# A change to a kernel

A Trainium2 kernel in raw Bass. Each change is traced through the code before it is run; then its result is given, and at the end why.

## The inputs

The reference program's inputs, by name, type and shape:

~~~text
x: float32 [16, 256, 256]
ctx_1024: float32 [16, 120, 256]
L0_attn_qkv_w: float32 [256, 768]
L0_attn_qkv_b: float32 [768]
L0_attn_gate_w: float32 [256, 256]
L0_attn_gate_b: float32 [256]
L0_attn_ln_g: float32 [256]
L0_attn_ln_b: float32 [256]
L0_xattn_Wq: float32 [256, 256]
L0_xattn_bq: float32 [256]
L0_xattn_Wk: float32 [256, 256]
L0_xattn_bk: float32 [256]
L0_xattn_Wv: float32 [256, 256]
L0_xattn_bv: float32 [256]
L0_xattn_Wo: float32 [256, 256]
L0_xattn_bo: float32 [256]
L0_ffn_gate_w: float32 [8, 256]
L0_ffn_w1: float32 [8, 256, 256]
L0_ffn_w2: float32 [8, 256, 256]
L0_ffn_w3: float32 [8, 256, 256]
L0_ffn_w1s: float32 [1, 256, 256]
L0_ffn_w2s: float32 [1, 256, 256]
L0_ffn_w3s: float32 [1, 256, 256]
~~~

## The kernel

This version passes the check below. Parts that the changes do not touch are left out, as marked.

~~~python
from contextlib import ExitStack
import concourse.bass as bass
from concourse import mybir
P = 128
ALU = mybir.AluOpType
ACT = mybir.ActivationFunctionType
AX = mybir.AxisListType
F32 = mybir.dt.float32
BF16 = mybir.dt.bfloat16
I32 = mybir.dt.int32
U32 = mybir.dt.uint32
LN_EPS = 1e-5
# ... lines 13 to 38 left out
):
    B, T, D = x.shape
    S = ctx_mem.shape[1]
    E = w13.shape[0]
    HEADS = 16
    HD = D // HEADS
    KC = D // P
    TT = T // P
    NT = B * TT
    HC = P // HD
    QH = HC // 2
    UNITS = TT * KC * 2
# ... lines 51 to 54 left out
    PR = 4
    rows_in = nc.dram_tensor("rows_in", (IDLE_ROW + P, D), F32, kind="Internal").ap()
    rows_out = nc.dram_tensor("rows_out", (EXPERT_TILES * P, D), F32, kind="Internal").ap()
    with ExitStack() as ctx:
        def sb(name, shape, dt=F32):
            return ctx.enter_context(nc.sbuf_tensor(name, shape, dt))
        def sem(name):
            return ctx.enter_context(nc.semaphore(name))
        banks = [ctx.enter_context(nc.psum_tensor(f"bank{i}", [P, 512], F32)) for i in range(8)]
        A, BB, C, DD, EE, FF, GG, HH = banks
        def half(bank):
            return bank[:].rearrange("p (a n) -> p a n", a=2)
        wqkv_sb = sb("wqkv_sb", [P, KC, 3 * D])
        wg_sb = sb("wg_sb", [P, KC, D])
        wq_sb = sb("wq_sb", [P, KC, D])
        wk_sb = sb("wk_sb", [P, KC, D])
        wv_sb = sb("wv_sb", [P, KC, D])
        wo_sb = sb("wo_sb", [P, KC, D])
        router_sb = sb("router_sb", [P, KC, E])
# ... lines 74 to 80 stand in the diff
        ident = sb("ident", [P, P])
        causal3 = sb("causal3", [P, 3, P])
        before = sb("before", [P, P], BF16)
        ones_b = sb("ones_b", [P, P], BF16)
        head_mask = sb("head_mask", [P, HC])
        pair_ones = sb("pair_ones", [S, 2, 2 * HD])
# ... lines 87 to 90 left out
        x3n_t = sb("x3n_t", [P, KC, B * T])
# ... lines 92 to 94 left out
        mv1 = sb("mv1", [P, TT, 2])
        var1 = sb("var1", [P, TT])
        rstd1 = sb("rstd1", [P, TT])
        z1 = sb("z1", [P, TT, D])
        xn_t = sb("xn_t", [P, KC, T])
        th = sb("th", [P, KC, T])
        gate = sb("gate", [P, KC, T])
        kg = sb("kg", [P, KC, T])
        kg1 = sb("kg1", [P, KC, T])
        ek = sb("ek", [P, KC, T])
        eq = sb("eq", [P, KC, T])
        q1 = sb("q1", [P, KC, T])
        q_t, k_t = q1, kg1
        v_ext = sb("v_ext", [P, TT, D + 1])
        at = sb("at", [P, 3, P])
        den = sb("den", [P, TT])
        rden = sb("rden", [P, TT])
        ctx_sb = sb("ctx_sb", [S, D])
        ctx_t = sb("ctx_t", [P, KC, S])
        k2 = sb("k2", [P, KC, S])
        k_blk = sb("k_blk", [P, KC, HC, S])
# ... lines 116 to 120 left out
        z2 = sb("z2", [P, TT, D])
        z2_t = sb("z2_t", [P, KC, T])
        q2_t = sb("q2_t", [P, KC, T])
        mx = sb("mx", [P, 2, QH])
        pr = sb("pr", [P, PR, QH, S])
        p_full = sb("p_full", [P, HEADS, T])
# ... lines 127 to 129 left out
        o_t = sb("o_t", [P, KC, T])
# ... lines 131 to 134 left out
        z3 = sb("z3", [P, TT, D])
        lg_t = sb("lg_t", [E, T])
        lg = sb("lg", [P, TT, E])
# ... lines 138 to 146 left out
        pick_b = sb("pick_b", [P, TT, E], BF16)
        base = sb("base", [P, E])
        posx = sb("posx", [P, TT, E])
# ... lines 150 to 183 left out
        cols_ready, const, zeroed = sem("cols_ready"), sem("const"), sem("zeroed")
        stats1_s, mv1_s, var1_s, rstd1_s, z1_s, z1t_p, xnt_s = (
            sem(n) for n in ("stats1_s", "mv1_s", "var1_s", "rstd1_s", "z1_s", "z1t_p", "xnt_s"))
        gate_p, k_p, q_p, v_p, sc_p, av_p = (sem(n) for n in ("gate_p", "k_p", "q_p", "v_p", "sc_p", "av_p"))
        th_s, gate_s, kg_s, kg1_s, ek_s, q1_s, qt_s, kt_s, v_s, at_s, den_s, rden_s, x2_s = (
            sem(n) for n in ("th_s", "gate_s", "kg_s", "kg1_s", "ek_s", "q1_s", "qt_s", "kt_s", "v_s", "at_s", "den_s",
                             "rden_s", "x2_s"))
        ctxt_p, k2_p, v2_p, z2t_p, q2_p, s_p, pt_p, o_p, den2_p, y_p = (
            sem(n) for n in ("ctxt_p", "k2_p", "v2_p", "z2t_p", "q2_p", "s_p", "pt_p", "o_p", "den2_p", "y_p"))
        ctxt_s, k2_s, kblk_s, vpad_s, stats2_s, mv2_s, var2_s, rstd2_s, z2_s, z2t_s, q2t_s = (
            sem(n) for n in ("ctxt_s", "k2_s", "kblk_s", "vpad_s", "stats2_s", "mv2_s", "var2_s", "rstd2_s", "z2_s",
                             "z2t_s", "q2t_s"))
        max_s, sub_s, exp_s, pt_s, rec_s, ot_s, xb_s, x3_s = (
            sem(n) for n in ("max_s", "sub_s", "exp_s", "pt_s", "rec_s", "ot_s", "xb_s", "x3_s"))
        stats3_s, mv3_s, var3_s, rstd3_s, z3_s, z3t_p, x3t_s, lgt_p, lgt_s, lg_p, lg_s = (
            sem(n) for n in ("stats3_s", "mv3_s", "var3_s", "rstd3_s", "z3_s", "z3t_p", "x3t_s", "lgt_p", "lgt_s",
                             "lg_p", "lg_s"))
        top_s, topi_s, topf_s, diff_s, ediff_s, esum_s, erec_s, score_s, pick_s, pickb_s, rank_p = (
            sem(n) for n in ("top_s", "topi_s", "topf_s", "diff_s", "ediff_s", "esum_s", "erec_s", "score_s", "pick_s",
                             "pickb_s", "rank_p"))
        posx_s, base_s, posm_s, posf_s, pos_s, xs_s, scattered = (
# ... lines 205 to 208 left out
        shared_in, w2_in = sem("shared_in"), sem("w2_in")
# ... lines 210 to 226 left out
        def after(eng, s, count):
            if not isinstance(count, int) or count > 0:
                eng.wait_ge(s, count)
        def apart(eng):
            eng.nop(nofuse=True)
        @block.sync
        def _(sp):
            sp.dma_start(x_all[:, 0:TT, :], x_v[0]).then_inc(x_in, 16)
            sp.dma_start(ctx_sb[:], ctx_mem[0]).then_inc(ctx_in, 16)
            for dst, src in weights:
                sp.dma_start(dst[:], src.rearrange("(c p) n -> p c n", p=P)).then_inc(w_in, 16)
            with sp.Fori(1, B) as b:
                sp.wait_ge(x_in, 16 * b)
                sp.dma_start(x_all[:, bass.ds(b * TT, TT), :], x_v[bass.ds(b, 1)].squeeze(0)).then_inc(x_in, 16)
                sp.wait_ge(ctxt_p, b)
                sp.dma_start(ctx_sb[:], ctx_mem[bass.ds(b, 1)].squeeze(0)).then_inc(ctx_in, 16)
            sp.wait_ge(den2_p, B)
            sp.dma_start(w2_sb, w2.rearrange("e (c p) n -> p e c n", p=P)).then_inc(w2_in, 16)
            sp.wait_ge(s_p, UNITS * B)
            for dst, src in shared_weights:
                sp.dma_start(dst, src.rearrange("(c p) n -> p c n", p=P)).then_inc(shared_in, 16)
            sp.wait_ge(scattered, 16 * B * TT * TOP_K)
            sp.wait_ge(padded, 16 * E)
            sp.wait_ge(idle_in, 16)
            sp.wait_ge(tab_s, 1)
            def load_tile(n, s):
                row = nc.sync.value_load(tab_r[0:1, bass.ds(n, 1)], min_val=0, max_val=IDLE_ROW)
                after(sp, xet_p, n - 1)
                sp.dma_start(xe[:, s, :], rows_in[bass.ds(row, P), :]).then_inc(xe_in[s], 16)
# ... lines 256 to 260 left out
            with sp.Fori(0, B) as b:
                sp.wait_ge(fin_s, b + 1)
                sp.dma_start(out_v[bass.ds(b, 1)].squeeze(0), fin).then_inc(fin_out, 16)
            sp.wait_ge(fin_out, 16 * B)
        @block.scalar
        def _(act):
            for i, v in enumerate(vectors):
                with nc.allow_non_contiguous_dma(reason="channels onto partitions, once"):
                    act.dma_start(cols[:, i, :], v.rearrange("(c p) -> p c", p=P)).then_inc(cols_in, 16)
            for dst, v in rows:
# ... lines 271 to 277 stand in the diff
                for c in range(KC):
                    i = act.activation(xn_t[:, c, :], half(A)[:, c, :], ACT.Identity,
                                       bias=cols[:, B_, c:c + 1], scale=cols[:, G_, c:c + 1])
# ... lines 281 to 298 stand in the diff
                after(act, kt_s, b)
                act.activation(ek[:], kg[:], ACT.Exp).then_inc(ek_s, 1)
# ... lines 301 to 338 stand in the diff
                for j in range(TT):
                    for k in range(TOP_K):
                        i = act.activation(xs[:, j, k, :], z3[:, j, :], ACT.Copy, scale=score[:, j, k:k + 1])
                i.then_inc(xs_s, 1)
            def router_exp(b):
                act.wait_ge(diff_s, b + 1)
                after(act, score_s, b)
                act.activation(ediff[:], diff[:], ACT.Exp).then_inc(ediff_s, 1)
# ... lines 347 to 376 stand in the diff
            with act.Fori(3, B - 1) as i:
                turn(i, True, True, True, True)
            turn(B - 1, True, True, True, False)
            turn(B, False, True, True, False)
            turn(B + 1, False, False, True, False)
            def tile_copy_x(n, s):
                act.wait_ge(xet_p, n + 1)
                after(act, h_p, n - 1)
                act.copy(xe_t[:, s], (A, BB)[s][:, 0:D].rearrange("p (c t) -> p c t", c=KC)).then_inc(xet_s, 1)
            def tile_tanh(n, s):
                act.wait_ge(h_p, n + 1)
                after(act, eu_s, n - 1)
                act.activation(eth[:, s, :], (C, DD)[s][:, 0:D], ACT.Tanh, scale=0.5).then_inc(eth_s, 1)
            def tile_copy_h(n, s):
                act.wait_ge(eht_p, n + 1)
                after(act, ey_p, n - 1)
                act.copy(eh_t[:, s], (EE, FF)[s][:, 0:D].rearrange("p (c t) -> p c t", c=KC)).then_inc(eht_s, 1)
# ... lines 394 to 418 left out
        def _(pool):
# ... lines 420 to 434 left out
            g.memset(v_ext[:, :, D:D + 1], 1.0).then_inc(zeroed, 1)
# ... lines 436 to 445 left out
            g.affine_select(out=head_mask[:], in_=head_mask[:], compare_op=ALU.is_ge, fill=0.0, base=0,
                            pattern=[[-HD, HC]], channel_multiplier=1).then_inc(zeroed, 1)
            pool.wait_ge(zeroed, 2)
            g.affine_select(out=head_mask[:], in_=head_mask[:], compare_op=ALU.is_ge, fill=0.0, base=HD - 1,
                            pattern=[[HD, HC]], channel_multiplier=-1).then_inc(const, 1)
# ... lines 451 to 456 stand in the diff
            def rstd(b, mv, mv_s, var, var_s, out_, out_s, twice, readers):
                pool.wait_ge(mv_s, b + 1)
                apart(pool)
                scale, offset = (1.0 + LN_EPS, LN_EPS * LN_EPS) if twice else (1.0, LN_EPS)
                g.tensor_scalar(var[:], mv[:, :, 1], scale, offset, ALU.mult, ALU.add).then_inc(var_s, 1)
# ... lines 462 to 480 stand in the diff
                x2 = x_all[:, bass.ds(b * TT, TT), :]
                g.tensor_tensor(x2, x2,
                                bo_row[:].rearrange("p (a d) -> p a d", a=1).to_broadcast([P, TT, D]),
                                ALU.add).then_inc(xb_s, 1)
            def scatter(b):
                pool.wait_ge(xs_s, b + 1)
                pool.wait_ge(pos_s, b + 1)
                apart(pool)
                for j in range(TT):
                    for k in range(TOP_K):
                        g.indirect_dma_start(
                            out=rows_in[:], out_offset=bass.IndirectOffsetOnAxis(ap=pos_cur[:, j, k:k + 1], axis=0),
# ... lines 493 to 512 stand in the diff
            with pool.Fori(3, B - 1) as i:
                turn(i, True, True, True, True)
            turn(B - 1, True, True, True, False)
            turn(B, False, True, True, False)
            turn(B + 1, False, False, True, False)
# ... lines 518 to 521 left out
            def store_tile(n, s):
                pool.wait_ge(ey_s, n + 1)
                after(pool, ey_out, 16 * n)
                g.dma_start(rows_out[bass.ds(n * P, P), :], ey[:, s, :]).then_inc(ey_out, 16)
# ... lines 526 to 532 left out
            def gather(b):
# ... lines 534 to 549 left out
                g.tensor_tensor(sum2, sum1, x_all[:, bass.ds(b * TT, TT), :], ALU.add).then_inc(sum2_s, 1)
# ... lines 551 to 554 left out
        def _(pe):
            def project(bank, w, c0, src, n=T):
                for m in range(KC):
                    for c in range(KC):
                        i = pe.matmul(half(bank)[:, m, 0:n], w[:, c, c0 + m * P:c0 + (m + 1) * P], src[:, c, 0:n],
                                      start=(c == 0), stop=(c == KC - 1))
                return i
            def project_rows(bank, src, w, c0):
                for j in range(TT):
                    for c in range(KC):
                        i = pe.matmul(half(bank)[:, j, :], src[:, c, j * P:(j + 1) * P], w[:, c, c0:c0 + D],
                                      start=(c == 0), stop=(c == KC - 1))
                return i
            def turn_tiles(bank, src):
                for j in range(TT):
                    for c in range(KC):
                        i = pe.transpose(half(bank)[:, c, j * P:(j + 1) * P], src[:, j, c * P:(c + 1) * P], ident[:])
# ... lines 572 to 597 stand in the diff
                        i = pe.matmul(BB[:, o0 * P:o0 * P + n], k_t[:, c, s0 * P:(s0 + 1) * P], q_t[:, c, t0 * P:T],
                                      start=(c == 0), stop=(c == KC - 1))
                i.then_inc(sc_p, 1)
            def values(b):
                pe.wait_ge(at_s, b + 1)
# ... lines 603 to 648 stand in the diff
                i.then_inc(pt_p, 1)
# ... lines 650 to 657 stand in the diff
                                pair = c * 4 + s
                                lhs = v_pad[:, pair, e, :] if w is None else w[:, e, :]
                                i = pe.matmul(half(bank)[s * 32:(s + 1) * 32, c, :], lhs, p_t[:, 2 * pair + e, :],
                                              start=(e == 0), stop=(e == 1), skip_group_check=True)
# ... lines 662 to 732 stand in the diff
            for i in range(3):
                turn(i, True, i >= 1, i >= 2, True)
            with pe.Fori(3, B - 1) as i:
# ... lines 736 to 742 left out
            pe.wait_ge(base_s, B)
            pe.wait_ge(x3_s, B)
# ... lines 745 to 810 left out
        def _(dve):
# ... lines 812 to 828 left out
            def moments1(b):
                dve.wait_ge(x_in, 16 * (b + 1))
                moments(b, stats1, stats1_s, mv1, mv1_s, z1_s)
            def norm1(b):
                after(dve, z1t_p, b)
                normalise(b, z1, mv1, rstd1, rstd1_s, z1_s)
            def k_gated(b):
                dve.wait_ge(k_p, b + 1)
# ... lines 837 to 843 stand in the diff
                dve.wait_ge(kg_s, b + 1)
                after(dve, sc_p, b)
                apart(dve)
                dve.tensor_scalar(kg1[:], kg[:], 1.0, None, ALU.add).then_inc(kg1_s, 1)
            def q_elu(b):
                dve.wait_ge(q1_s, b + 1)
                dve.scalar_tensor_tensor(out=q_t[:], in0=eq[:], scalar=1.0, in1=q1[:], op0=ALU.min,
                                         op1=ALU.max).then_inc(qt_s, 1)
            def k_elu(b):
                dve.wait_ge(ek_s, b + 1)
                dve.wait_ge(kg1_s, b + 1)
                dve.scalar_tensor_tensor(out=k_t[:], in0=ek[:], scalar=1.0, in1=kg1[:], op0=ALU.min,
                                         op1=ALU.max).then_inc(kt_s, 1)
# ... lines 857 to 863 stand in the diff
                dve.wait_ge(sc_p, b + 1)
                after(dve, av_p, b)
                dve.tensor_tensor(at[:].rearrange("p a n -> p (a n)"), BB[:, 0:3 * P],
# ... lines 867 to 879 stand in the diff
                i.then_inc(x2_s, 1)
            def moments2(b):
                dve.wait_ge(x2_s, b + 1)
                moments(b, stats2, stats2_s, mv2, mv2_s, z2_s)
            def norm2(b):
                after(dve, z2t_p, b)
                normalise(b, z2, mv2, rstd2, rstd2_s, z2_s)
# ... lines 887 to 893 stand in the diff
                                          ALU.add)
                i.then_inc(vpad_s, 1)
            def soft_shift(b, u):
                bank = (EE, FF)[u % 2][:, 0:QH * S].rearrange("p (h s) -> p h s", h=QH)
# ... lines 898 to 922 stand in the diff
            def norm3(b):
                after(dve, z3t_p, b)
                after(dve, xs_s, b)
                normalise(b, z3, mv3, rstd3, rstd3_s, z3_s)
# ... lines 927 to 936 stand in the diff
                    i = dve.max(top[:, j, :], lg[:, j, :])
                i.then_inc(top_s, 1)
                dve.wait_ge(top_s, b + 1)
                apart(dve)
# ... lines 941 to 945 left out
                dve.tensor_tensor(diff[:, :, E:E + TOP_K], top[:, :, 0:TOP_K],
                                  top[:, :, 0:1].to_broadcast([P, TT, TOP_K]), ALU.subtract).then_inc(diff_s, 1)
# ... lines 948 to 957 left out
                dve.tensor_tensor(pick_b[:], pick[:, :, 0, :], pick[:, :, 1, :], ALU.add).then_inc(pickb_s, 1)
            def score_rows(b):
                dve.wait_ge(ediff_s, b + 1)
                dve.tensor_reduce(esum[:], ediff[:, :, 0:E], AX.X, ALU.add).then_inc(esum_s, 1)
                dve.wait_ge(esum_s, b + 1)
                dve.reciprocal(erec[:], esum[:]).then_inc(erec_s, 1)
                dve.wait_ge(erec_s, b + 1)
                after(dve, xs_s, b)
                dve.tensor_tensor(score[:], ediff[:, :, E:E + TOP_K],
                                  erec[:].rearrange("p (j a) -> p j a", a=1).to_broadcast([P, TT, TOP_K]),
# ... lines 968 to 978 stand in the diff
                dve.wait_ge(posm_s, b + 1)
                pos_b = pos_f[:, bass.ds(b * TT, TT), :]
                dve.tensor_reduce(pos_b, posm[:], AX.X, ALU.add).then_inc(posf_s, 1)
                dve.wait_ge(posf_s, b + 1)
                after(dve, scattered, 16 * TT * TOP_K * b)
                apart(dve)
                dve.tensor_copy(pos_cur[:], pos_b).then_inc(pos_s, 1)
# ... lines 986 to 1027 stand in the diff
            dve.wait_ge(base0_s, 1)
            moments1(0)
            norm1(0)
# ... lines 1031 to 1037 left out
            dve.wait_ge(base_s, B)
            dve.tensor_scalar(pad_i[:], base[:], iota_p[:, 0:1], None, ALU.add).then_inc(padi_s, 1)
            dve.tensor_tensor(cnt[:], base[:], ebase[:], ALU.subtract).then_inc(tab_step, 1)
            dve.wait_ge(tab_step, 1)
            dve.tensor_scalar(tiles_i[:], cnt[:], 1.0 / P, 0.5 - 0.5 / P, ALU.mult, ALU.add).then_inc(tab_step, 1)
# ... lines 1043 to 1083 left out
            def tile_silu(n, s):
                bank = (C, DD)[s]
# ... lines 1086 to 1160 left out
~~~

## The check

Each version is built for the chip and then run in the instruction-level simulator with its race detector on. The run must end, and the outputs must be finite and agree with the reference within bounds. A version can fail by a data race, a semaphore race, a deadlock, NaN or inf, wrong values, a read of memory that it has not written, or a refusal by the build. The simulator fills memory that was never written with NaN and refuses most reads of bytes that still belong to an earlier tile.

## Change 1, to the kernel above

~~~diff
--- before.py
+++ after.py
@@ -74,7 +74,7 @@
         w13_sb = sb("w13_sb", [P, E, KC, 2 * D])
         cols = sb("cols", [P, 8, KC])
         G_, B_, BQ, BK, BG, BQ2, BK2 = range(7)
-        cols2 = sb("cols2", [P, 3, KC])
+        cols2 = sb("cols2", [P, 4, KC])
         bv_row = sb("bv_row", [P, D])
         bv2_row = sb("bv2_row", [P, D])
         bo_row = sb("bo_row", [P, D])
@@ -271,7 +271,7 @@
                 act.dma_start(dst[:], v.rearrange("(a d) -> a d", a=1).to_broadcast([P, D])).then_inc(cols_in, 16)
             act.dma_start(w13_sb[:], w13.rearrange("e (c p) n -> p e c n", p=P)).then_inc(exp_w_in, 16)
             act.wait_ge(cols_in, N_COLS)
-            act.wait_ge(cols_ready, 3)
+            act.wait_ge(cols_ready, 4)
             def norm_t(b):
                 act.wait_ge(z1t_p, b + 1)
                 after(act, v_p, b)
@@ -281,18 +281,20 @@
                 i.then_inc(xnt_s, 1)
             def gate_tanh(b):
                 act.wait_ge(gate_p, b + 1)
-                after(act, gate_s, b)
-                for c in range(KC):
-                    i = act.activation(th[:, c, :], half(BB)[:, c, :], ACT.Tanh, bias=cols2[:, 1, c:c + 1], scale=0.5)
+                for c in range(KC):
+                    i = act.activation(th[:, c, :], half(A)[:, c, :], ACT.Tanh, bias=cols2[:, 1, c:c + 1], scale=0.5)
                 i.then_inc(th_s, 1)
+                act.wait_ge(th_s, b + 1)
+                after(act, kg_s, b)
+                act.activation(gate[:], th[:], ACT.Identity, bias=cols2[:, 3, 0:1], scale=0.5).then_inc(gate_s, 1)
             def q_exp(b):
                 act.wait_ge(q_p, b + 1)
                 after(act, qt_s, b)
                 after(act, sc_p, b)
                 for c in range(KC):
-                    act.activation(eq[:, c, :], half(DD)[:, c, :], ACT.Exp, bias=cols[:, BQ, c:c + 1])
-                for c in range(KC):
-                    i = act.activation(q1[:, c, :], half(DD)[:, c, :], ACT.Identity, bias=cols2[:, 0, c:c + 1])
+                    act.activation(eq[:, c, :], half(A)[:, c, :], ACT.Exp, bias=cols[:, BQ, c:c + 1])
+                for c in range(KC):
+                    i = act.activation(q1[:, c, :], half(A)[:, c, :], ACT.Identity, bias=cols2[:, 0, c:c + 1])
                 i.then_inc(q1_s, 1)
             def k_exp(b):
                 act.wait_ge(kg_s, b + 1)
@@ -301,38 +303,38 @@
             def ctx_copy(b):
                 act.wait_ge(ctxt_p, b + 1)
                 after(act, v2_p, b)
-                act.copy(ctx_t[:].rearrange("p c s -> p (c s)"), C[:, 0:KC * S]).then_inc(ctxt_s, 1)
+                act.copy(ctx_t[:].rearrange("p c s -> p (c s)"), A[:, 0:KC * S]).then_inc(ctxt_s, 1)
             def k2_bias(b):
                 act.wait_ge(k2_p, b + 1)
-                after(act, kblk_s, b)
-                for c in range(KC):
-                    i = act.activation(k2[:, c, :], half(DD)[:, c, 0:S], ACT.Identity, bias=cols[:, BK2, c:c + 1])
+                after(act, kblk_s, KC * b)
+                for c in range(KC):
+                    i = act.activation(k2[:, c, :], half(BB)[:, c, 0:S], ACT.Identity, bias=cols[:, BK2, c:c + 1])
                 i.then_inc(k2_s, 1)
             def z2_copy(b):
                 act.wait_ge(z2t_p, b + 1)
                 after(act, q2_p, b)
-                act.copy(z2_t[:], half(GG)).then_inc(z2t_s, 1)
+                act.copy(z2_t[:], half(BB)).then_inc(z2t_s, 1)
             def q2_scale(b):
                 act.wait_ge(q2_p, b + 1)
                 after(act, s_p, UNITS * b)
                 for c in range(KC):
-                    i = act.activation(q2_t[:, c, :], half(HH)[:, c, :], ACT.Identity, bias=cols2[:, 2, c:c + 1],
+                    i = act.activation(q2_t[:, c, :], half(DD)[:, c, :], ACT.Identity, bias=cols2[:, 2, c:c + 1],
                                        scale=SCALE)
                 i.then_inc(q2t_s, 1)
             def soft_exp(b, u):
                 act.wait_ge(sub_s, UNITS * b + u + 1)
                 act.activation(pr[:, u % PR], pr[:, u % PR], ACT.Exp).then_inc(exp_s, 1)
             def p_copy(b, u):
-                j, h0 = u // 4, (u % 4) * QH
+                j, h0 = (u // 2) % 2, (u // 4) * HC + (u % 2) * QH
                 act.wait_ge(pt_p, UNITS * b + u + 1)
                 if u == 0:
-                    after(act, den2_p, b)
+                    after(act, o_p, b)
                 bank = (GG, HH)[u % 2]
                 act.copy(p_t[:, h0:h0 + QH, j * P:(j + 1) * P],
                          bank[0:S, :].rearrange("s (h t) -> s h t", h=QH)).then_inc(pt_s, 1)
             def x3_copy(b):
                 act.wait_ge(z3t_p, b + 1)
-                act.copy(x3n_t[:, :, bass.ds(b * T, T)], half(EE)).then_inc(x3t_s, 1)
+                act.copy(x3n_t[:, :, bass.ds(b * T, T)], half(C)).then_inc(x3t_s, 1)
             def scale_rows(b):
                 act.wait_ge(score_s, b + 1)
                 after(act, scattered, 16 * TT * TOP_K * b)
@@ -347,30 +349,34 @@
             def turn(i, has1, has2, has3, more1):
                 j, l = i - 1, i - 2
                 if has1:
-                    gate_tanh(i)
-                    q_exp(i)
-                    k_exp(i)
-                if has2:
-                    z2_copy(j)
-                if has3:
-                    x3_copy(l)
-                if has2:
-                    q2_scale(j)
-                for u in range(UNITS + 2):
+                    ctx_copy(i)
+                for u in range(UNITS + 1):
                     if has2 and u < UNITS:
                         soft_exp(j, u)
-                    if has3 and u == 2:
-                        router_exp(l)
-                    if has2 and u >= 2:
-                        p_copy(j, u - 2)
+                    if has1 and u == 0:
+                        gate_tanh(i)
+                    if has1 and u == 1:
+                        k2_bias(i)
+                    if has1 and u == 3:
+                        q_exp(i)
                     if has3 and u == 5:
-                        scale_rows(l)
-                    if has1 and u == 7:
-                        ctx_copy(i)
-                    if has1 and u == 8:
-                        k2_bias(i)
-                if more1:
-                    norm_t(i + 1)
+                        x3_copy(l)
+                    if has2 and 1 <= u < UNITS:
+                        p_copy(j, u - 1)
+                    if has1 and u == 1:
+                        k_exp(i)
+                    if more1 and u == 6:
+                        norm_t(i + 1)
+                if has1:
+                    z2_copy(i)
+                if has3:
+                    router_exp(l)
+                if has2:
+                    p_copy(j, UNITS - 1)
+                if has1:
+                    q2_scale(i)
+                if has3:
+                    scale_rows(l)
             norm_t(0)
             for i in range(3):
                 turn(i, True, i >= 1, i >= 2, True)
@@ -451,6 +457,7 @@
             pool.wait_ge(const, 1)
             g.dma_start(rows_in[IDLE_ROW:IDLE_ROW + P, :], zeros[:]).then_inc(idle_in, 16)
             pool.wait_ge(cols_in, N_COLS)
+            g.memset(cols2[:, 3, :], 0.5).then_inc(cols_ready, 1)
             g.tensor_scalar(cols2[:, 0, :], cols[:, BQ, :], 1.0, None, ALU.add).then_inc(cols_ready, 1)
             g.tensor_scalar(cols2[:, 1, :], cols[:, BG, :], 0.5, None, ALU.mult).then_inc(cols_ready, 1)
             g.tensor_scalar(cols2[:, 2, :], cols[:, BQ2, :], SCALE, None, ALU.mult).then_inc(cols_ready, 1)
@@ -462,19 +469,12 @@
                 pool.wait_ge(var_s, b + 1)
                 after(pool, readers, b)
                 g.tensor_tensor(out_[:], var[:], minus_half[:], ALU.pow).then_inc(out_s, 1)
-            def gate_affine(b):
-                pool.wait_ge(th_s, b + 1)
-                after(pool, kg_s, b)
-                apart(pool)
-                g.tensor_scalar(gate[:], th[:], 0.5, 0.5, ALU.mult, ALU.add).then_inc(gate_s, 1)
-            def k_blocks(b):
+            def k_blocks(b, c):
                 pool.wait_ge(k2_s, b + 1)
-                after(pool, s_p, UNITS * b)
-                for c in range(KC):
-                    i = g.tensor_tensor(k_blk[:, c], k2[:, c:c + 1, :].to_broadcast([P, HC, S]),
-                                        head_mask[:].rearrange("p (h a) -> p h a", a=1).to_broadcast([P, HC, S]),
-                                        ALU.mult)
-                i.then_inc(kblk_s, 1)
+                after(pool, s_p, UNITS * b - UNITS // KC * (KC - 1 - c))
+                g.tensor_tensor(k_blk[:, c], k2[:, c:c + 1, :].to_broadcast([P, HC, S]),
+                                head_mask[:].rearrange("p (h a) -> p h a", a=1).to_broadcast([P, HC, S]),
+                                ALU.mult).then_inc(kblk_s, 1)
             def residual_bias(b):
                 pool.wait_ge(x2_s, b + 1)
                 pool.wait_ge(z2_s, b + 1)
@@ -493,20 +493,18 @@
                             in_=xs[:, j, k, :], in_offset=None).then_inc(scattered, 16)
             def turn(i, has1, has2, has3, more1):
                 j, l = i - 1, i - 2
+                if more1:
+                    rstd(i + 1, mv1, mv1_s, var1, var1_s, rstd1, rstd1_s, True, z1_s)
+                if has2:
+                    residual_bias(j)
                 if has3:
                     rstd(l, mv3, mv3_s, var3, var3_s, rstd3, rstd3_s, False, z3_s)
                 if has1:
-                    gate_affine(i)
-                if has2:
-                    residual_bias(j)
-                if has1:
+                    k_blocks(i, 0)
                     rstd(i, mv2, mv2_s, var2, var2_s, rstd2, rstd2_s, False, z2_s)
-                if more1:
-                    rstd(i + 1, mv1, mv1_s, var1, var1_s, rstd1, rstd1_s, True, z1_s)
+                    k_blocks(i, 1)
                 if has3:
                     scatter(l)
-                if has1:
-                    k_blocks(i)
             rstd(0, mv1, mv1_s, var1, var1_s, rstd1, rstd1_s, True, z1_s)
             for i in range(3):
                 turn(i, True, i >= 1, i >= 2, True)
@@ -572,26 +570,28 @@
                 return i
             def z1_turn(b):
                 pe.wait_ge(z1_s, b + 1)
-                after(pe, v_s, b)
-                if not isinstance(b, int) or b >= 3:
-                    pe.wait_ge(base_s, b - 2)
+                after(pe, x2_s, b)
                 turn_tiles(A, z1).then_inc(z1t_p, 1)
             def gate_proj(b):
                 pe.wait_ge(xnt_s, b + 1)
-                after(pe, at_s, b)
-                project(BB, wg_sb, 0, xn_t).then_inc(gate_p, 1)
+                pe.wait_ge(ctxt_s, b + 1)
+                project(A, wg_sb, 0, xn_t).then_inc(gate_p, 1)
             def k_proj(b):
-                after(pe, vpad_s, b)
-                project(C, wqkv_sb, D, xn_t).then_inc(k_p, 1)
+                if not isinstance(b, int) or b >= 2:
+                    pe.wait_ge(rec_s, b - 1)
+                elif b == 1:
+                    pe.wait_ge(q2t_s, 1)
+                project(DD, wqkv_sb, D, xn_t).then_inc(k_p, 1)
             def q_proj(b):
-                after(pe, k2_s, b)
-                project(DD, wqkv_sb, 0, xn_t).then_inc(q_p, 1)
+                pe.wait_ge(th_s, b + 1)
+                project(A, wqkv_sb, 0, xn_t).then_inc(q_p, 1)
             def v_proj(b):
-                project_rows(A, xn_t, wqkv_sb, 2 * D).then_inc(v_p, 1)
+                pe.wait_ge(k2_s, b + 1)
+                project_rows(BB, xn_t, wqkv_sb, 2 * D).then_inc(v_p, 1)
             def scores(b):
                 pe.wait_ge(kt_s, b + 1)
                 pe.wait_ge(qt_s, b + 1)
-                pe.wait_ge(th_s, b + 1)
+                pe.wait_ge(v_s, b + 1)
                 for s0, t0, o0 in ((0, 0, 0), (1, 1, 2)):
                     n = T - t0 * P
                     for c in range(KC):
@@ -603,46 +603,44 @@
                 pe.wait_ge(v_s, b + 1)
                 pe.wait_ge(kg_s, b + 1)
                 pe.wait_ge(q1_s, b + 1)
-                pe.matmul(C[:, 0:D + 1], at[:, 0, :], v_ext[:, 0, :], start=True, stop=True)
-                pe.matmul(DD[:, 0:D + 1], at[:, 1, :], v_ext[:, 0, :], start=True, stop=False)
-                pe.matmul(DD[:, 0:D + 1], at[:, 2, :], v_ext[:, 1, :], start=False, stop=True).then_inc(av_p, 1)
+                pe.matmul(DD[:, 0:D + 1], at[:, 0, :], v_ext[:, 0, :], start=True, stop=True)
+                pe.matmul(A[:, 0:D + 1], at[:, 1, :], v_ext[:, 0, :], start=True, stop=False)
+                pe.matmul(A[:, 0:D + 1], at[:, 2, :], v_ext[:, 1, :], start=False, stop=True).then_inc(av_p, 1)
             def ctx_turn(b):
                 pe.wait_ge(ctx_in, 16 * (b + 1))
-                pe.wait_ge(x2_s, b + 1)
-                for c in range(KC):
-                    i = pe.transpose(C[:, c * S:(c + 1) * S], ctx_sb[:, c * P:(c + 1) * P], ident[0:S, 0:S])
+                pe.wait_ge(xnt_s, b + 1)
+                for c in range(KC):
+                    i = pe.transpose(A[:, c * S:(c + 1) * S], ctx_sb[:, c * P:(c + 1) * P], ident[0:S, 0:S])
                 i.then_inc(ctxt_p, 1)
             def k2_proj(b):
                 pe.wait_ge(ctxt_s, b + 1)
-                project(DD, wk_sb, 0, ctx_t, S).then_inc(k2_p, 1)
+                after(pe, vpad_s, b)
+                project(BB, wk_sb, 0, ctx_t, S).then_inc(k2_p, 1)
             def v2_proj(b):
-                for c in range(KC):
-                    i = pe.matmul(C[0:S, 0:D], ctx_t[:, c, :], wv_sb[:, c, :], start=(c == 0), stop=(c == KC - 1))
+                pe.wait_ge(z2t_s, b + 1)
+                for c in range(KC):
+                    i = pe.matmul(BB[0:S, 0:D], ctx_t[:, c, :], wv_sb[:, c, :], start=(c == 0), stop=(c == KC - 1))
                 i.then_inc(v2_p, 1)
             def z2_turn(b):
                 pe.wait_ge(z2_s, b + 1)
-                after(pe, x3_s, b)
-                turn_tiles(GG, z2).then_inc(z2t_p, 1)
+                pe.wait_ge(at_s, b + 1)
+                turn_tiles(BB, z2).then_inc(z2t_p, 1)
             def q2_proj(b):
                 pe.wait_ge(z2t_s, b + 1)
-                after(pe, pt_s, UNITS * b)
-                project(HH, wq_sb, 0, z2_t).then_inc(q2_p, 1)
+                pe.wait_ge(x2_s, b + 1)
+                project(DD, wq_sb, 0, z2_t).then_inc(q2_p, 1)
             def head_scores(b, u):
-                j, c, h0 = u // 4, (u // 2) % 2, (u % 2) * QH
+                c, j, h0 = u // 4, (u // 2) % 2, (u % 2) * QH
                 if u == 0:
                     pe.wait_ge(q2t_s, b + 1)
-                    pe.wait_ge(kblk_s, b + 1)
-                    after(pe, x3t_s, b)
-                if u == 1:
-                    after(pe, lgt_s, b)
-                if u >= 2:
-                    pe.wait_ge(sub_s, UNITS * b + u - 1)
+                if u % 4 == 0:
+                    pe.wait_ge(kblk_s, KC * b + c + 1)
+                after(pe, sub_s, UNITS * b + u - 1)
                 pe.matmul((EE, FF)[u % 2][:, 0:QH * S], q2_t[:, c, j * P:(j + 1) * P],
                           k_blk[:, c, h0:h0 + QH, :], start=True, stop=True).then_inc(s_p, 1)
             def p_turn(b, u):
                 pe.wait_ge(exp_s, UNITS * b + u + 1)
-                if u >= 2:
-                    pe.wait_ge(pt_s, UNITS * b + u - 1)
+                after(pe, pt_s, UNITS * b + u - 1)
                 bank = (GG, HH)[u % 2]
                 for h in range(QH):
                     i = pe.transpose(bank[0:S, h * P:(h + 1) * P], pr[:, u % PR, h, :], ident[:])
@@ -650,8 +648,11 @@
             def head_values(b):
                 pe.wait_ge(vpad_s, b + 1)
                 pe.wait_ge(pt_s, UNITS * (b + 1))
-                pe.wait_ge(sub_s, UNITS * (b + 1))
-                for bank, w, done in ((EE, None, o_p), (FF, pair_ones, den2_p)):
+                if not isinstance(b, int) or b + 2 <= B:
+                    pe.wait_ge(q2t_s, b + 2 if not isinstance(b, int) else min(b + 2, B))
+                for bank, w, done in ((DD, pair_ones, den2_p), (C, None, o_p)):
+                    if w is None:
+                        after(pe, base_s, b)
                     for c in range(KC):
                         for e in range(2):
                             for s in range(4):
@@ -662,71 +663,75 @@
                     i.then_inc(done, 1)
             def out_proj(b):
                 pe.wait_ge(ot_s, b + 1)
-                project_rows(GG, o_t, wo_sb, 0).then_inc(y_p, 1)
+                project_rows(C, o_t, wo_sb, 0).then_inc(y_p, 1)
             def z3_turn(b):
                 pe.wait_ge(z3_s, b + 1)
-                pe.wait_ge(ot_s, b + 1)
-                turn_tiles(EE, z3).then_inc(z3t_p, 1)
+                turn_tiles(C, z3).then_inc(z3t_p, 1)
             def logits_t(b):
                 pe.wait_ge(x3t_s, b + 1)
                 for c in range(KC):
-                    i = pe.matmul(FF[0:E, 0:T], router_sb[:, c, :], x3n_t[:, c, bass.ds(b * T, T)],
+                    i = pe.matmul(C[0:E, 0:T], router_sb[:, c, :], x3n_t[:, c, bass.ds(b * T, T)],
                                   start=(c == 0), stop=(c == KC - 1))
                 i.then_inc(lgt_p, 1)
-            def logits(b, with1):
+            def logits(b):
                 pe.wait_ge(lgt_s, b + 1)
-                if with1:
-                    pe.wait_ge(v_s, b + 3)
                 apart(pe)
                 for j in range(TT):
-                    i = pe.transpose(A[:, j * E:(j + 1) * E], lg_t[:, j * P:(j + 1) * P], ident[0:E, 0:E])
+                    i = pe.transpose(C[:, j * E:(j + 1) * E], lg_t[:, j * P:(j + 1) * P], ident[0:E, 0:E])
                 i.then_inc(lg_p, 1)
             def ranks(b):
                 pe.wait_ge(pickb_s, b + 1)
                 pe.wait_ge(lg_s, b + 1)
-                pe.matmul(A[:, 0:E], before[:], pick_b[:, 0, :], start=True, stop=True)
-                pe.matmul(A[:, E:2 * E], before[:], pick_b[:, 1, :], start=True, stop=False)
-                pe.matmul(A[:, E:2 * E], ones_b[:], pick_b[:, 0, :], start=False, stop=True)
-                pe.matmul(A[:, 2 * E:3 * E], ones_b[:], pick_b[:, 0, :], start=True, stop=False)
-                pe.matmul(A[:, 2 * E:3 * E], ones_b[:], pick_b[:, 1, :], start=False, stop=True).then_inc(rank_p, 1)
+                pe.matmul(C[:, 0:E], before[:], pick_b[:, 0, :], start=True, stop=True)
+                pe.matmul(C[:, E:2 * E], before[:], pick_b[:, 1, :], start=True, stop=False)
+                pe.matmul(C[:, E:2 * E], ones_b[:], pick_b[:, 0, :], start=False, stop=True)
+                pe.matmul(C[:, 2 * E:3 * E], ones_b[:], pick_b[:, 0, :], start=True, stop=False)
+                pe.matmul(C[:, 2 * E:3 * E], ones_b[:], pick_b[:, 1, :], start=False, stop=True).then_inc(rank_p, 1)
             def turn(i, has1, has2, has3, more1):
                 j, l = i - 1, i - 2
+                if has2:
+                    v2_proj(j)
                 if has1:
-                    gate_proj(i)
-                    k_proj(i)
-                    q_proj(i)
-                    v_proj(i)
-                if has2:
-                    z2_turn(j)
+                    ctx_turn(i)
                 if has3:
-                    z3_turn(l)
-                if has2:
-                    q2_proj(j)
-                if has3:
-                    logits_t(l)
-                for u in range(UNITS + 2):
+                    head_values(l)
+                for u in range(UNITS + 1):
                     if has2 and u < UNITS:
                         head_scores(j, u)
                     if has1 and u == 0:
+                        gate_proj(i)
+                    if has1 and u == 1:
+                        k2_proj(i)
+                    if has3 and u == 5:
+                        z3_turn(l)
+                    if has1 and u == 3:
+                        q_proj(i)
+                    if has2 and 1 <= u < UNITS:
+                        p_turn(j, u - 1)
+                    if has1 and u == 1:
+                        k_proj(i)
+                    if has3 and u == 2:
+                        out_proj(l)
+                    if has1 and u == 3:
+                        v_proj(i)
+                    if has1 and u == 4:
                         scores(i)
-                    if has3 and u == 1:
-                        logits(l, has1)
-                    if has1 and u == 3:
+                    if has1 and u == 5:
                         values(i)
-                    if has3 and u == 5:
-                        ranks(l)
-                    if has2 and u >= 2:
-                        p_turn(j, u - 2)
-                    if has1 and u == 7:
-                        ctx_turn(i)
-                    if has1 and u == 8:
-                        k2_proj(i)
-                        v2_proj(i)
-                if more1:
-                    z1_turn(i + 1)
+                    if has3 and u == 6:
+                        logits_t(l)
+                    if more1 and u == 6:
+                        z1_turn(i + 1)
+                if has3:
+                    logits(l)
+                if has1:
+                    z2_turn(i)
                 if has2:
-                    head_values(j)
-                    out_proj(j)
+                    p_turn(j, UNITS - 1)
+                if has1:
+                    q2_proj(i)
+                if has3:
+                    ranks(l)
             pe.wait_ge(const, 1)
             pe.wait_ge(w_in, 16 * len(weights))
             z1_turn(0)
@@ -837,7 +842,7 @@
                 dve.wait_ge(gate_s, b + 1)
                 after(dve, ek_s, b)
                 for c in range(KC):
-                    i = dve.scalar_tensor_tensor(out=kg[:, c, :], in0=half(C)[:, c, :], scalar=cols[:, BK, c:c + 1],
+                    i = dve.scalar_tensor_tensor(out=kg[:, c, :], in0=half(DD)[:, c, :], scalar=cols[:, BK, c:c + 1],
                                                  in1=gate[:, c, :], op0=ALU.add, op1=ALU.mult)
                 i.then_inc(kg_s, 1)
             def k_plus(b):
@@ -857,7 +862,7 @@
             def v_bias(b):
                 dve.wait_ge(v_p, b + 1)
                 after(dve, av_p, b)
-                dve.tensor_tensor(v_ext[:, :, 0:D], half(A),
+                dve.tensor_tensor(v_ext[:, :, 0:D], half(BB),
                                   bv_row[:].rearrange("p (a d) -> p a d", a=1).to_broadcast([P, TT, D]),
                                   ALU.add).then_inc(v_s, 1)
             def mask(b):
@@ -867,13 +872,13 @@
                                   causal3[:].rearrange("p a n -> p (a n)"), ALU.mult).then_inc(at_s, 1)
             def residual1(b):
                 dve.wait_ge(av_p, b + 1)
-                for j, bank in enumerate((C, DD)):
+                for j, bank in enumerate((DD, A)):
                     i = dve.tensor_scalar(den[:, j:j + 1], bank[:, D:D + 1], DEN_EPS, None, ALU.add)
                 i.then_inc(den_s, 1)
                 dve.wait_ge(den_s, b + 1)
                 dve.reciprocal(rden[:], den[:]).then_inc(rden_s, 1)
                 dve.wait_ge(rden_s, b + 1)
-                for j, bank in enumerate((C, DD)):
+                for j, bank in enumerate((DD, A)):
                     xj = x_all[:, bass.ds(b * TT + j, 1), :].squeeze(1)
                     i = dve.scalar_tensor_tensor(out=xj, in0=bank[:, 0:D], scalar=rden[:, j:j + 1], in1=xj,
                                                  op0=ALU.mult, op1=ALU.add)
@@ -887,7 +892,7 @@
             def v_place(b):
                 dve.wait_ge(v2_p, b + 1)
                 after(dve, o_p, b)
-                src = C[0:S, 0:D].rearrange("s (g e d) -> s g e d", e=2, d=HD)
+                src = BB[0:S, 0:D].rearrange("s (g e d) -> s g e d", e=2, d=HD)
                 bias = bv2_row[0:S, :].rearrange("s (g e d) -> s g e d", e=2, d=HD)
                 for e in range(2):
                     i = dve.tensor_tensor(v_pad[:, :, e, e * HD:(e + 1) * HD], src[:, :, e, :], bias[:, :, e, :],
@@ -898,25 +903,22 @@
                 dve.wait_ge(s_p, UNITS * b + u + 1)
                 dve.tensor_reduce(mx[:, u % 2, :], bank, AX.X, ALU.max).then_inc(max_s, 1)
                 dve.wait_ge(max_s, UNITS * b + u + 1)
-                if u < PR:
-                    after(dve, den2_p, b)
-                else:
-                    dve.wait_ge(pt_p, UNITS * b + u + 1 - PR)
+                after(dve, pt_p, UNITS * b + u + 1 - PR)
                 dve.tensor_tensor(pr[:, u % PR], bank,
                                   mx[:, u % 2, :].rearrange("p (h a) -> p h a", a=1).to_broadcast([P, QH, S]),
                                   ALU.subtract).then_inc(sub_s, 1)
             def soft_divide(b):
                 dve.wait_ge(den2_p, b + 1)
                 after(dve, y_p, b)
-                dve.reciprocal(o_t[:], half(FF)).then_inc(rec_s, 1)
+                dve.reciprocal(o_t[:], half(DD)).then_inc(rec_s, 1)
                 dve.wait_ge(rec_s, b + 1)
                 dve.wait_ge(o_p, b + 1)
-                dve.tensor_tensor(o_t[:], half(EE), o_t[:], ALU.mult).then_inc(ot_s, 1)
+                dve.tensor_tensor(o_t[:], half(C), o_t[:], ALU.mult).then_inc(ot_s, 1)
             def residual2(b):
                 dve.wait_ge(y_p, b + 1)
                 dve.wait_ge(xb_s, b + 1)
                 x2 = x_all[:, bass.ds(b * TT, TT), :]
-                dve.tensor_tensor(x2, half(GG), x2, ALU.add).then_inc(x3_s, 1)
+                dve.tensor_tensor(x2, half(C), x2, ALU.add).then_inc(x3_s, 1)
             def moments3(b):
                 dve.wait_ge(x3_s, b + 1)
                 moments(b, stats3, stats3_s, mv3, mv3_s, z3_s)
@@ -927,10 +929,10 @@
             def logits_copy(b):
                 dve.wait_ge(lgt_p, b + 1)
                 after(dve, lg_p, b)
-                dve.tensor_copy(lg_t[:], FF[0:E, 0:T]).then_inc(lgt_s, 1)
+                dve.tensor_copy(lg_t[:], C[0:E, 0:T]).then_inc(lgt_s, 1)
             def choose(b):
                 dve.wait_ge(lg_p, b + 1)
-                dve.tensor_copy(lg[:], A[:, 0:TT * E].rearrange("p (j e) -> p j e", j=TT)).then_inc(lg_s, 1)
+                dve.tensor_copy(lg[:], C[:, 0:TT * E].rearrange("p (j e) -> p j e", j=TT)).then_inc(lg_s, 1)
                 dve.wait_ge(lg_s, b + 1)
                 apart(dve)
                 for j in range(TT):
@@ -968,11 +970,11 @@
                                   ALU.mult).then_inc(score_s, 1)
             def place(b):
                 dve.wait_ge(rank_p, b + 1)
-                dve.tensor_tensor(posx[:], A[:, 0:TT * E].rearrange("p (j e) -> p j e", j=TT),
+                dve.tensor_tensor(posx[:], C[:, 0:TT * E].rearrange("p (j e) -> p j e", j=TT),
                                   base[:].rearrange("p (a e) -> p a e", a=1).to_broadcast([P, TT, E]),
                                   ALU.add).then_inc(posx_s, 1)
                 dve.wait_ge(posx_s, b + 1)
-                dve.tensor_tensor(base[:], A[:, 2 * E:3 * E], base[:], ALU.add).then_inc(base_s, 1)
+                dve.tensor_tensor(base[:], C[:, 2 * E:3 * E], base[:], ALU.add).then_inc(base_s, 1)
                 for k in range(TOP_K):
                     i = dve.tensor_tensor(posm[:, :, k, :], pick[:, :, k, :], posx[:], ALU.mult)
                 i.then_inc(posm_s, 1)
@@ -986,42 +988,43 @@
             def turn(i, has1, has2, has3, more1):
                 j, l = i - 1, i - 2
                 if has3:
-                    moments3(l)
-                    norm3(l)
-                if has1:
-                    k_gated(i)
-                    k_plus(i)
-                    q_elu(i)
-                    v_bias(i)
-                    k_elu(i)
-                if has3:
-                    logits_copy(l)
+                    soft_divide(l)
+                if has2:
+                    v_place(j)
                 for u in range(UNITS):
                     if has2:
                         soft_shift(j, u)
-                    if has3 and u == 0:
-                        choose(l)
+                    if more1 and u == 0:
+                        moments1(i + 1)
                     if has1 and u == 1:
+                        k_gated(i)
+                        k_plus(i)
+                    if has3 and u == 2:
+                        residual2(l)
+                        moments3(l)
+                    if u == 3:
+                        if more1:
+                            norm1(i + 1)
+                        if has1:
+                            q_elu(i)
+                            k_elu(i)
+                        if has3:
+                            norm3(l)
+                        if has1:
+                            v_bias(i)
+                    if has1 and u == 4:
                         mask(i)
-                    if has3 and u == 2:
-                        score_rows(l)
-                    if has1 and u == 3:
+                    if has1 and u == 5:
                         residual1(i)
                         moments2(i)
-                    if more1 and u == 4:
-                        moments1(i + 1)
-                    if has3 and u == 4:
-                        place(l)
-                    if has1 and u == 5:
+                    if has3 and u == 6:
+                        logits_copy(l)
+                    if has1 and u == 6:
                         norm2(i)
-                    if more1 and u == 6:
-                        norm1(i + 1)
-                if has2:
-                    soft_divide(j)
-                if has1:
-                    v_place(i)
-                if has2:
-                    residual2(j)
+                if has3:
+                    choose(l)
+                    score_rows(l)
+                    place(l)
             dve.wait_ge(const, 1)
             dve.wait_ge(cols_in, N_COLS)
             dve.tensor_copy(base[:], ebase[:]).then_inc(base0_s, 1)
~~~

### Trace

1. Hunks in order.
 - cols2 grows to four rows; ACT waits cols_ready 4.
 - gate_tanh reads A and also makes gate. q_exp reads A, ctx_copy A, k2_bias BB (kblk_s counts KC per batch), z2_copy BB, q2_scale DD, x3_copy C.
 - p_copy changes its j/h0 order, and its reuse wait goes from den2_p to o_p.
 - The ACT turn is reordered. Pool gains a memset of cols2 row 3, loses gate_affine, splits k_blocks by c, and reorders its turn.
 - PE: A holds z1, ctx, gate, q and half of av; BB holds k2, v, scores, z2 and v2; DD holds k, av, q2 and den2; C holds o, y, z3 and the router; EE/FF hold head scores; GG/HH hold p.
 - head_values now runs in turn i for l, den2 first into DD, then o into C.
 - DVE follows the same banks; the soft_shift wait is uniform; its turn is reordered.

2. cols2 row 3. `g.memset(cols2[:, 3, :], 0.5)` writes every KC entry and increments cols_ready; three tensor_scalars give the rest, total 4. ACT waits 4 before any use, so bias `cols2[:, 3, 0:1]` is 0.5 and gate = 0.5·th + 0.5. The same-engine read of th has `act.wait_ge(th_s, b + 1)`. Is the next th write ordered after the gate read? k_exp waited kg_s, and k_gated waited gate_s before it. Closed.

3. Bank A in turn i: z1_turn(i) read by norm_t, xnt_s i+1; ctx_turn waits that. gate_proj waits ctxt_s i+1, q_proj waits th_s i+1, values waits q1_s i+1, and z1_turn(i+1) waits x2_s i+1 through `after(pe, x2_s, b)`. Each overwrite follows the last reader.

4. Bank BB: v2_proj(j) waits z2t_s j+1. k2_proj(i) waits vpad_s i, which is v_place(j). v_proj waits k2_s, scores waits v_s, z2_turn waits at_s. No open edge.

5. Bank DD: head_values(l) waits q2t_s l+2 = i, so q2_scale(i-1) has read. k_proj(i) waits rec_s i-1 = l+1; for i = 1 it waits q2t_s 1. values waits kg_s; q2_proj waits x2_s. At b = B-1 the wait is skipped, but b = B-2 already waited q2t_s B. Closed.

6. Bank C for l: o waits base_s l; out_proj waits ot_s; z3_turn waits z3_s, after residual2; logits_t waits x3t_s; logits waits lgt_s; ranks waits lg_s. place reads the ranks under posx_s and then base_s. Closed.

7. Counts, with UNITS = 8 (TT = KC = 2). k_blocks(i,0) needs s_p 8i-4, which is head_scores(j,3), the last reader of c = 0; k_blocks(i,1) needs 8i. For i = 0 the values are -4 and 0, both skipped. kblk_s runs 1, 2 for batch 0 and 3, 4 for batch 1; head_scores waits 2b+1 at u = 0 and 2b+2 at u = 4. The new unit order has c = u//4, and p_copy's h0 = (u//4)·HC + (u%2)·QH agrees with it.
 pr slots: soft_shift(b,0) needs pt_p 8b-3, unit 4 of the batch before, same slot 0. EE/FF need sub_s 8b+u-1, GG/HH pt_s 8b+u-1: two units back in both cases.

8. Is there a cycle? Turn i, u = 1: PE issues head_scores 1, k2_proj, p_turn 0, k_proj. ACT issues soft_exp 1, k2_bias, p_copy 0, k_exp. k_exp needs kg_s from DVE u = 1, which needs k_p and the gate_s of u = 0. At u = 3 q_proj precedes p_turn 2, as q_exp precedes p_copy 2. At u = 5 z3_turn precedes p_turn 4, as x3_copy precedes p_copy 4. Pool's mv3 comes from DVE u = 2, k2_s from ACT u = 1 and mv2 from DVE u = 5, in its own order. The middle and last turns have no cycle in the printed lines.

9. p_t and v_pad inside the loop. Both are read by the o matmuls, which now end head_values. p_copy(j,0) waits o_p j = l+1, and v_place(j) waits o_p j. Both are covered, including for the reversed order of den2 and o.

10. Other users of den2_p as a release. SP has an unchanged line: `sp.wait_ge(den2_p, B)` then `sp.dma_start(w2_sb, w2.rearrange("e (c p) n -> p e c n", p=P))`. w2_sb is passed without `[:]`, as a view, like the shared destinations; its definition is left out. What memory is being released? Before the change the loop was `((EE, None, o_p), (FF, pair_ones, den2_p))`, so den2_p B meant every matmul of the last head_values had finished. p_copy used den2_p as exactly the release of p_t. p_full is allocated `[P, HEADS, T]` although p_t holds only S rows, and its 16·256·4 = 16384 bytes per partition have the form of an expert weight tensor [P, E, KC, D] (16384 bytes if E = 8). The printed evidence points to w2_sb over p_full; the alias line itself is not printed.

11. Follow the last trip. In turn B+1, l = B-1, PE issues 16 den2 matmuls into DD; the last raises den2_p to B. It then waits base_s B-1, already met by turn B, and issues 16 matmuls `v_pad[:, pair, e, :]` × `p_t[:, 2 * pair + e, :]` into C, raising o_p to B. SP needs only den2_p B and starts the w2 DMA. Does anything else hold SP? Its earlier waits are x_in and ctxt_p up to B-1, both older. PE waits nothing from SP before those matmuls. The DMA write and the o matmuls' reads of p_t have no edge, and the Trainium skill's architecture page says engines synchronise only through semaphores. PE's completion order does not help, because the signal is attached before the second half.

12. Other overlay load: `sp.wait_ge(s_p, UNITS * B)` is met at head_scores(B-1,7) in turn B, after v2_proj(B-1) and all the projections with wqkv, wg, wk, wq and wv in PE order. PE matmuls finish in program order, so those weights are free. The expert tail's waits base_s B and x3_s B come after the last C reads, and the EE to HH readers are covered by earlier waits of the last batch.

13. Weighing: banks, counts and turn order close. The swap of den2 and o leaves SP's release at den2_p one half too early, on every schedule. The forecast is an unordered DMA write of w2 against the last o matmuls' reads of p_t; the remaining doubt is the unprinted overlay line.

Verdict before the run: it fails with a data race (chance of passing: 14 in 100).

### Result

The version failed with a data race.

~~~text
RaceCondition: Single-core race (core 0)
WRITE(p_full) without proper synchronization with prior op READ(p_full) which is PE instruction #2080, but this WRITE is only synchronized with PE instructions through #2079. The current op is SDMA packets on HWDGE queue of SP (qSPDynamicHW) engines 0,1,2,3,4,5,6,7,8,9,10,11,12,13,14,15 (#39 on engine 0).
Prior Instruction I-2088 :  PE Matmult wait:S[base_s]>=15 out=[dt.float32@bank2_set:[[512, 32], [1, 256]]] in=[dt.float32@p_full_set:[[4096, 120], [1, 256]], dt.float32@v_pad_set:[[512, 120], [1, 32]]] start_tensor_calc=True stop_tensor_calc=False tile_size=(128, 32) tile_position=(0, 0) 
Current Instruction I-91 :  SP DMACopy wait:S[den2_p]>=16 out=[dt.float32@p_full_set:[[4096, 128], [256, 16], [1, 256]]] in=[dt.float32@in_w2_set:[[256, 128], [32768, 16], [1, 256]]] queue=qSPDynamicHW mode=Copy oob_is_err=True cce_op=AluOpType.bypass single_packet=False ant_dge_precooked=True  update:S[w2_in]+=16
~~~

## Trying a fix

Step 11 found it: I-91 writes p_full on `den2_p` >= 16, ordered only through PE #2079, while #2080, I-2088, waits `base_s` >= 15 and reads p_full. SP must wait for `o_p`, now the last signal, keeping the new den2-first order; no other printed release shares the slip.

~~~diff
--- before.py
+++ after.py
@@ -241,5 +241,5 @@
                 sp.wait_ge(ctxt_p, b)
                 sp.dma_start(ctx_sb[:], ctx_mem[bass.ds(b, 1)].squeeze(0)).then_inc(ctx_in, 16)
-            sp.wait_ge(den2_p, B)
+            sp.wait_ge(o_p, B)
             sp.dma_start(w2_sb, w2.rearrange("e (c p) n -> p e c n", p=P)).then_inc(w2_in, 16)
             sp.wait_ge(s_p, UNITS * B)
~~~

The last `o_p` increment sits on the final matmul that reads `p_t`, and those matmuls follow the den2 ones and the wait for all `pt_s`, so the w2 write follows every printed access. The count stays B, and PE waits for nothing from SP before raising it, so no cycle appears. The remaining risk is a second fault in the reordered turns or an unprinted overlay, hidden because the run stopped here. Chance of passing: 85 in 100.

The patched version passed the check.

The run confirms the cure in the simulator; the patched version was not run on a chip. The order added is the order needed: the w2 load is held until the last o matmuls have read `p_t`. The forecast's "PE waits for nothing from SP before raising it" is false: `ctx_turn` waits `ctx_in`, which SP's DMAs raise. SP issues those loads before the `o_p` wait, so no cycle follows.

## Why change 1 failed

The deciding rule is the Trainium skill's, from its architecture page: engines synchronise only through semaphores, so a signal releases no read issued after it. Before the change, `den2_p` was raised by the last matmul of `head_values`, so SP's unchanged wait covered every read of `p_t`. A chip can be harmed, with w2 values read in place of probabilities; whether the timing hits there was not run.

The trace in hindsight. The forecast was right, and step 11 decided it. Two details in step 11 are false. One is "already met by turn B": the increment to B-1 comes from `place(B-2)` on DVE, which waits for `rank_p` from `ranks(B-2)`, PE's last work in turn B. No printed PE wait holds the denominator half for it, so PE can still stall between the halves, which widens the window. The other is "PE waits nothing from SP before those matmuls": `ctx_turn` waits `ctx_in`, raised by earlier SP loads, which leaves the race as it was. Step 10 inferred the overlay, whose alias line is not printed; the message settles it, with 16 blocks of 256 over `p_full`, so E = 8 at KC = 2. Step 12 rested on the unprinted destinations of the shared weights; the pass of the patched version speaks for it in the simulator only.

To carry over. When a change reorders the parts of a function that raise different semaphores, check every waiter on each of them, unchanged DMA queues included, for one that used the formerly last semaphore as the release of a buffer that the part now coming later still uses.
